# A change to a kernel

A Trainium2 kernel in raw Bass. Each change is traced through the code before it is run; then its result is given, and at the end why.

## The inputs

From the reference program:

~~~python
kernel_name = 'mk_flamingo_gated_d2_seqx_r8_79eb75'
~~~

The reference program's inputs, by name, type and shape:

~~~text
x: float32 [16, 128, 256]
ctx_2048: float32 [16, 128, 256]
g_xattn: float32 [2]
g_ffn: float32 [2]
L0_xattn_ssm_kernel: float32 [16, 256]
L0_xattn_D: float32 [16]
L0_ffn_w12: float32 [8, 256, 256]
L0_ffn_w3: float32 [8, 256, 128]
L0_ffn_router_w: float32 [8, 256]
L0_ffn_expert_bias: float32 [8]
L0_ffn_sw1: float32 [1024, 256]
L0_ffn_sw2: float32 [1024, 256]
L0_ffn_sw3: float32 [256, 1024]
L1_ffn_Wr: float32 [32, 256]
L1_ffn_br: float32 [32]
L1_ffn_W1: float32 [32, 128, 256]
L1_ffn_W2: float32 [32, 256, 128]
L1_ffn_Ws1: float32 [256, 256]
L1_ffn_Ws2: float32 [256, 256]
~~~

## The kernel

This version passes the check below. Parts that the changes do not touch are left out, as marked.

~~~python
from contextlib import ExitStack
import concourse.bass as bass
from concourse import mybir
F32 = mybir.dt.float32
F32R = mybir.dt.float32r
BF16 = mybir.dt.bfloat16
ALU = mybir.AluOpType
ACT = mybir.ActivationFunctionType
AX_X = mybir.AxisListType.X
P = 128
NB = 16
D = 256
T = NB * P
NH0, HD0 = 16, 8
NH1, HD1 = 16, 16
# ... lines 16 to 19 left out
SCALE1 = HD1 ** -0.5
ROUTE_SCALE = 2.5
BLK = 512
# ... lines 23 to 27 left out
S = 4
# ... lines 29 to 33 left out
        self.n += by
        return self.n
def ap_of(view, offset, dims):
    return bass.AP(view.tensor, view.offset + offset, [list(view.ap[0])] + dims)
def build(nc, x, ctx_win, k_blk, v_rows, g_x, g_f, kpad, d_skip, wu0, rw0, eb0, wu1, rw1, br1,
          ident_c, anti_c, identb_c, causal_c, out):
    top = ExitStack()
    with top:
        def sb(name, shape, dt=F32, ctx=top):
# ... lines 43 to 51 stand in the diff
        rstd = sb("rstd", [P, NB])
        ident = sb("ident", [P, P])
        tg = sb("tg", [P, 4])
        router = {tag: (sb(f"router_{tag}", [P, 2, E]), sb(f"router_bias_{tag}", [P, E])) for tag, E in (("f0", E0), ("f1", E1))}
        mhalf = sb("mhalf", [P, NB])
        vpe = sb("vpe", [P, NB])
        nmean = sb("neg_mean", [P, NB])
        nshift = sb("neg_mean_scaled", [P, NB])
        gates0 = nc.dram_tensor("gates0", (E0, T), F32, kind="Internal").ap()
        gates1 = nc.dram_tensor("gates1", (E1, T), F32, kind="Internal").ap()
# ... lines 62 to 72 left out
        def keep_clock(pe, bank_, n):
            for _ in range(n):
                pe.matmul(bank_[:, 0:P], ident[:], ident[:], start=True, stop=True)
        deviation_sems = {p: (sem(f"{p}_moments"), sem(f"{p}_var_ready"), sem(f"{p}_rstd_ready")) for p in ("a", "f0", "c", "f1")}
        shift_sems = {p: (sem(f"{p}_mean_negated"), sem(f"{p}_shift_ready")) for p in ("a", "c")}
        shift_sems["f1"] = shift_sems["a"]
        SHIFT0 = {"a": 0, "c": 0, "f1": 2}
        def part_of(phase, part):
            first = BPB if phase == "a" else 2 * BPB
            return slice(first, NB) if part else slice(0, first)
        def variances(dve, phase, part):
            moments_made, ready, _ = deviation_sems[phase]
            bs = part_of(phase, part)
# ... lines 86 to 88 left out
            dve.wait_ge(moments_made, part + 1)
            dve.tensor_scalar(vpe[:, bs], mv[:, bs, 1], EPS, None, ALU.add).then_inc(ready, 1)
        def deviations(pool, phase, part):
            _, ready, done = deviation_sems[phase]
            bs = part_of(phase, part)
            pool.wait_ge(ready, part + 1)
            pool.tensor_tensor(rstd[:, bs], vpe[:, bs], mhalf[:, bs], ALU.pow).then_inc(done, 1)
        def negated(dve, phase, part):
            bs = part_of(phase, part)
            dve.tensor_scalar(nmean[:, bs], mv[:, bs, 0], -1.0, None, ALU.mult).then_inc(shift_sems[phase][0], 1)
        def shifts(pool, phase, part):
            bs = part_of(phase, part)
            pool.wait_ge(shift_sems[phase][0], SHIFT0[phase] + part + 1)
            pool.wait_ge(deviation_sems[phase][2], part + 1)
            pool.tensor_tensor(nshift[:, bs], nmean[:, bs], rstd[:, bs], ALU.mult).then_inc(shift_sems[phase][1], 1)
        pa = ExitStack()
        with pa:
            NG, NQ = NB // BPB, NB
            WIN, COLS, KR = 16, 52, 4
            CW = sb("ctx_windows", [P, NG, 4, 2, 16, WIN], ctx=pa)
            KV = sb("pair_products", [P, KR, 2, 16, COLS], ctx=pa)
# ... lines 110 to 134 left out
            x_bank = bk(7)
            REDUCE_AT = {2: 0, 3: 1, 4: 2, 5: 3}
            TURN_AT = {5: 0, 6: 1}
            def acc_bank(b):
                return bk(7 if b >= NB - BPB and b % 2 else 6)[:, 0:D]
            with nc.Block() as block:
                @block.sync
                def _(sp):
                    xv = x.rearrange("(b p) d -> p b d", p=P)
                    def rows(i):
                        sp.dma_start(X[:, 4 * i:4 * i + 4, :], xv[:, 4 * i:4 * i + 4, :]).then_inc(s_x[i], 16)
                    def kernel_table(hq):
                        src = bass.AP(kpad.tensor, kpad.offset + 4 * hq * 384, [[1, P], [384, 4], [1, D]])
                        sp.dma_start(TM[:, 4 * hq:4 * hq + 4, :], src).then_inc(s_kt[hq], 16)
                    def window_quad(hq):
                        sp.dma_start(CW[:, 0, hq].rearrange("p c n w -> p (c n w)"), ctx_win[0, :, hq]).then_inc(s_cq[hq], 16)
                    def window_group(g):
                        sp.dma_start(CW[:, g].rearrange("p q c n w -> p (q c n w)"),
# ... lines 153 to 155 left out
                    rows(0)
# ... lines 157 to 159 left out
                    for i in range(1, NG):
                        rows(i)
                    for g in range(1, NG):
                        window_group(g)
                    for tag, rw, rbias in (("f0", rw0, eb0), ("f1", rw1, br1)):
                        sp.dma_start(router[tag][0][:], rw.rearrange("(c p) e -> p c e", p=P)).then_inc(s_rl, 16)
                        sp.dma_start(router[tag][1][:], rbias.partition_broadcast(P)).then_inc(s_rl, 16)
                @block.gpsimd
                def _(pool):
# ... lines 169 to 171 left out
                    def ring_free(q):
# ... lines 173 to 177 left out
                        if q >= KR:
                            pool.wait_ge(s_y, 2 * (q - KR) + 2)
                    def pairs(q):
                        ring_free(q)
                        win = CW[:, q // 4, q % 4].rearrange("p c n w -> p (c n w)")
                        dst = KV[:, q % KR].rearrange("p c n e -> p (c n e)")
# ... lines 184 to 192 left out
                    pairs(0)
                    pairs(1)
# ... lines 195 to 197 left out
                    pairs(2)
                    pairs(3)
                    for q in range(1, NQ + 1):
                        if q + 3 < NQ:
                            pairs(q + 3)
# ... lines 203 to 210 left out
                def _(act):
                    act.dma_start(ident[:], ident_c).then_inc(s_c, 16)
# ... lines 213 to 216 left out
                    def q_windows(g, half):
# ... lines 218 to 220 left out
                        src = x_bank.rearrange("p (b h i) -> p h b i", b=BPB, i=HD0)
                        for copy in range(2):
                            last = act.activation(qx[:, g % 2, half, :, :, copy, :], src, ACT.Copy)
                        last.then_inc(s_qx, 1)
                    def squares(q):
# ... lines 226 to 230 left out
                        if q >= KR:
                            act.wait_ge(s_y, 2 * (q - KR) + 2)
                        win = CW[:, g, hq].rearrange("p c n w -> p (c n) w")
                        dst = KV[:, q % KR].rearrange("p c n e -> p (c n) e")
                        act.activation(dst[:, :, 0:8], win[:, :, 3:11], ACT.Square).then_inc(s_sq, 1)
                    def normed(g):
# ... lines 237 to 240 left out
                        for j in range(BPB):
                            b = BPB * g + j
                            last = act.activation(xn[:, g % 2, j, :], X[:, b, :], ACT.Identity, bias=nshift[:, b:b + 1],
                                                  scale=rstd[:, b:b + 1])
# ... lines 245 to 254 left out
                    for q in range(NQ - KR):
                        squares(q + KR)
# ... lines 257 to 262 left out
                def _(pe):
                    def turn(g, half):
# ... lines 265 to 267 left out
                        for j in range(BPB):
                            last = pe.transpose(x_bank[:, j * P:(j + 1) * P], xn[:, g % 2, j, half * P:(half + 1) * P], ident[:])
                        last.then_inc(s_xt, 1)
                    def convolve(g, hq, half):
# ... lines 272 to 280 left out
                        for hh in range(4):
                            h = 4 * hq + hh
                            o = ap_of(bank[n % 3][:, hh // 2, :], 256 * (hh % 2), [[64, BPB], [1, COLS]])
                            def moving(c):
                                return KV[:, q % KR, c, 4 * hh:4 * hh + 4, :]
# ... lines 286 to 291 left out
                    def reduce(b):
# ... lines 293 to 296 left out
                        for half in range(2):
                            for k in range(4):
                                last = pe.matmul(acc_bank(b)[:, half * P:(half + 1) * P], Z[:, g % 2, half, j, k, :], ident[:],
                                                 start=(k == 0), stop=(k == 3), is_transpose=True, skip_group_check=True)
# ... lines 301 to 303 left out
                    keep_clock(pe, bk(6), 16)
# ... lines 305 to 317 left out
                def _(dve):
# ... lines 319 to 324 left out
                        dve.wait_ge(s_kt[hq], 16)
                        for h in range(4 * hq, 4 * hq + 4):
                            last = dve.scalar_tensor_tensor(TM[:, h, 0:P], anti[:], dbc[:, h:h + 1], TM[:, h, 0:P], ALU.mult, ALU.add)
                        last.then_inc(s_td, 1)
                    def weigh(g, hq, half):
                        n = 8 * g + 2 * hq + half
                        dve.wait_ge(s_y, n + 1)
                        if hq == 0:
# ... lines 333 to 339 stand in the diff
                            dve.tensor_tensor(ap_of(dst, 1024 * j + 32 * hq, [[8, 4], [P, 5], [1, 8]]),
                                              ap_of(src, 64 * j, [[256, 4], [11, 5], [1, 8]]),
                                              ap_of(q, 16 * j, [[64, 4], [1, 5], [1, 8]]), ALU.mult)
                            last = dve.tensor_tensor(ap_of(dst, 1024 * j + 32 * hq + 5 * P, [[8, 4], [P, 3], [1, 8]]),
                                                     ap_of(src, 64 * j + 30, [[256, 4], [-10, 3], [1, 8]]),
                                                     ap_of(q, 16 * j + 5, [[64, 4], [1, 3], [1, 8]]), ALU.mult)
                        last.then_inc(s_z, 1)
                    def residual(b):
# ... lines 348 to 366 left out
                                dve.wait_ge(s_st, st.n)
                                variances(dve, "a", 1)
                                negated(dve, "a", 1)
                            if g > 0 and r in REDUCE_AT:
                                residual(BPB * (g - 1) + REDUCE_AT[r])
                            if g == 2 and r == 6:
                                dve.wait_ge(s_sd, 2 * BPB)
                                variances(dve, "f0", 0)
# ... lines 375 to 381 stand in the diff
        KM = sb("k_blocks_sb", [P, KLR, 4 * P], ctx=pn)
        K1 = sb("k_blocks_hi", [P, KR, 4 * P], F32R, pn)
# ... lines 384 to 390 stand in the diff
        s_kl = s_cq + s_cg[0:2]
        s_vl = [s_cg[2], s_kt[0]]
        LOADED = 16
        s_cc = sem("c_causal_loaded")
        s_k1 = sem("c_k_hi_ready")
        s_k2 = sem("c_k_lo_ready")
        s_n = sem("c_normed")
        s_hi = sem("c_x_hi")
        s_lo = sem("c_x_lo")
        s_xt = sem("c_x_t")
# ... lines 401 to 423 stand in the diff
            if b >= 2:
                act.wait_ge(s_lo, b - 1)
            act.activation(xc[:, b % 2, :], X[:, b, :], ACT.Identity, bias=nshift[:, b:b + 1],
                           scale=rstd[:, b:b + 1]).then_inc(s_n, 1)
        def query_hi(act, b):
# ... lines 429 to 456 stand in the diff
            load_values(sp, 1)
        def attention_ahead_act(act, left):
            if left in (12, 11, 4):
                query_normed(act, {12: 0, 11: 1, 4: 2}[left])
            if left in (11, 10, 3):
                query_hi(act, {11: 0, 10: 1, 3: 2}[left])
            if left in (9, 8, 7, 6):
                key_hi(act, 9 - left)
            if left in (6, 3):
                query_copy(act, {6: 0, 3: 1}[left])
        def attention_ahead_pe(pe, left):
            if left in (8, 5):
                query_turned(pe, {8: 0, 5: 1}[left])
# ... lines 470 to 477 stand in the diff
        class Stage:
            pass
        tail = Stage()
        def feed_forward(pf, tag, E, U, gated, wu, gates, tgcol, route, final):
            F = Stage()
            WC = 768 if gated else 512
            LA = 1 if gated else 4
            LY = 0 if gated else 3
# ... lines 486 to 510 left out
            s_lgc = sem(f"{tag}_logits_copied")
# ... lines 512 to 546 left out
            prep = bk(3)
            os_ = ahead_scaled
            def out_turned(pe, p, s, i, dst):
# ... lines 550 to 552 left out
                for j in (2 * i, 2 * i + 1):
                    for c in range(2):
                        last = pe.transpose(dst[:, (j % 2) * D + c * P:(j % 2) * D + (c + 1) * P],
                                            os_[:, s, c, j * P:(j + 1) * P], ident[:])
                last.then_inc(s_ot, 1)
            def out_added(dve, p, s, i, src):
# ... lines 559 to 562 left out
                dve.tensor_tensor(xv, src, xv, ALU.add).then_inc(s_xa, 1)
# ... lines 564 to 567 left out
            def acc(s):
                return bank[2 + s]
# ... lines 570 to 581 left out
            def spread_bank(j):
                return bk((2, 0, 1, 3)[j])
# ... lines 584 to 602 left out
            def weights(sp, Nu):
                if Nu >= S:
                    sp.wait_ge(s_wo, Nu - S + 1)
                sp.dma_start(wraw[:, Nu % S, :], wu[Nu % U]).then_inc(s_wl[Nu % S], 16)
            def w_hi(act, Nu):
# ... lines 608 to 610 left out
                act.activation(whi[:, Nu % S, :], wraw[:, Nu % S, :], ACT.Copy).then_inc(s_wh, 1)
            def w_lo(eng, Nu):
                eng.wait_ge(s_wh, Nu + 1)
                eng.tensor_tensor(wlo[:, Nu % S, :], wraw[:, Nu % S, :], whi[:, Nu % S, :].bitcast(F32),
                                  ALU.subtract).then_inc(s_wo, 1)
            def y_lo(eng, K):
                eng.wait_ge(s_yh, K + 1)
                eng.tensor_tensor(ylo[:, K % S, :], y[:, K % S, :], yhi[:, K % S, :].bitcast(F32),
                                  ALU.subtract).then_inc(s_yl, 1)
            def router_hi(act):
                act.wait_ge(s_rl, 64)
                act.activation(rwh[:].rearrange("p c e -> p (c e)"), rwf[:].rearrange("p c e -> p (c e)"), ACT.Copy).then_inc(s_rw, 1)
            def router_lo(dve):
                dve.wait_ge(s_rw, 1)
                dve.tensor_tensor(rwl[:], rwf[:], rwh[:].bitcast(F32), ALU.subtract).then_inc(s_rw, 1)
            def normed_row(act, m, j):
                b = m * BPB + j
                act.wait_ge(shift_sems[tag][1], SHIFT0[tag] + 1)
                last = act.activation(xn[:, m % 2, j, :], X[:, b, :], ACT.Identity, bias=nshift[:, b:b + 1], scale=rstd[:, b:b + 1])
                if j == BPB - 1:
                    last.then_inc(s_n, 1)
            def transposed(pe, m, c, dst):
                pe.wait_ge(s_n, m + 1)
                for j in range(BPB):
                    last = pe.transpose(dst[:, j * P:(j + 1) * P], xn[:, m % 2, j, c * P:(c + 1) * P], ident[:])
                last.then_inc(s_t, 1)
            def x_hi(act, m, c, src):
                act.wait_ge(s_t, 2 * m + c + 1)
                act.activation(xh[:, c, m * BLK:(m + 1) * BLK], src, ACT.Copy).then_inc(s_h, 1)
            def x_lo(dve, m, c, src):
                dve.wait_ge(s_h, 2 * m + c + 1)
                tok = slice(m * BLK, (m + 1) * BLK)
                dve.tensor_tensor(xl[:, c, tok], src, xh[:, c, tok].bitcast(F32), ALU.subtract).then_inc(s_l, 1)
            def logits_t(pe, m, dst):
                pe.wait_ge(s_l, 2 * m + 2)
                tok = slice(m * BLK, (m + 1) * BLK)
# ... lines 647 to 652 left out
            def logits_t_copy(act, m, src):
# ... lines 654 to 656 left out
                act.activation(lts[:], src[0:E, :], ACT.Copy).then_inc(s_lc, 1)
            def logits(pe, m, dst):
                pe.wait_ge(s_lc, m + 1)
                for j in range(BPB):
                    last = pe.transpose(dst[:, j * E:(j + 1) * E], lts[:, j * P:(j + 1) * P], ident[0:E, 0:E])
                last.then_inc(s_lg, 1)
            def logits_copy(dve, m, src):
# ... lines 664 to 666 left out
                rt.logits(dve, src[:, 0:BPB * E].rearrange("p (b e) -> p b e", e=E),
                          slice((m % 2) * BPB, (m % 2 + 1) * BPB), s_lgc)
            def sync(sp):
                def gate_rows(K):
# ... lines 671 to 675 left out
                    sp.wait_ge(s_gst[blk % 2], 16 * (blk // 2 + 1))
                    if j >= S + SPREAD:
                        sp.wait_ge(s_gu if gated else s_yd, j - S + 1)
                    row = gates[where(K)[2] - NS:where(K)[2] - NS + 1, blk * BLK:(blk + 1) * BLK]
                    sp.dma_start(G[:, j % S, :], row.rearrange("a t -> (a t)").partition_broadcast(P)).then_inc(s_gl[j % S], 16)
                def store_gates(m):
                    sp.wait_ge(s_gc, m + 1)
                    sp.dma_start(gates[:, m * BLK:(m + 1) * BLK], gts[:, m % 2, :]).then_inc(s_gst[m % 2], 16)
                if gated:
                    for Nu in range(S):
                        weights(sp, Nu)
                for K in range(NK):
                    Nu = K // 2
                    if K % 2 == 0 and Nu + S < 2 * U:
                        weights(sp, Nu + S)
# ... lines 691 to 694 left out
                    if not final and K == NK - 16:
                        attention_loads(sp)
                if final:
                    rows = out.rearrange("(b p) d -> p b d", p=P)
                    for i in range(8):
                        sp.wait_ge(s_xa, i + 1)
                        sp.dma_start(rows[:, 2 * i:2 * i + 2, :], X[:, 2 * i:2 * i + 2, :]).then_inc(s_fin, 16)
                    sp.wait_ge(s_fin, 16 * 8)
# ... lines 703 to 713 left out
            def scalar(act):
                def hidden(K):
                    act.wait_ge(s_hg, K + 1)
                    if gated:
                        if K >= S:
                            act.wait_ge(s_yd, K - S + 1)
                        act.activation(r[:, K % S, :], bk(2 * K % 3), ACT.Silu).then_inc(s_ac, 1)
                    else:
                        act.activation(r[:, K % S, :], bk(K % 3), ACT.Relu).then_inc(s_ac, 1)
# ... lines 723 to 727 left out
                def y_hi(K):
# ... lines 729 to 736 left out
                    act.activation(yhi[:, K % S, :], y[:, K % S, :], ACT.Copy).then_inc(s_yh, 1)
                def out_scaled(p, s):
# ... lines 739 to 741 left out
                    for c in range(1 if final and p > 0 and s > 0 else 2):
                        last = act.activation(os_[:, s, c, :], acc(s)[:, c, :], ACT.Copy, scale=tg[:, tgcol:tgcol + 1])
                    last.then_inc(s_os, 1)
                def sigmoid(p):
                    act.wait_ge(s_lgc, 2 * p + 2)
# ... lines 747 to 749 left out
                def gates_t_copy(m):
# ... lines 751 to 753 left out
                    act.activation(gts[:, m % 2, :], prep[0:E, :], ACT.Copy).then_inc(s_gc, 1)
# ... lines 755 to 807 left out
            def vector(dve):
                def gated_y(K):
# ... lines 810 to 818 left out
                    dve.tensor_tensor(y[:, K % S, :], bk((2 * K + 1) % 3), (r if shared(K) else t)[:, K % S, :],
# ... lines 820 to 832 left out
                def residual(p, s, i, src):
                    out_added(dve, p, s, i, src)
                def normed(m):
# ... lines 836 to 838 left out
                    for j in range(BPB):
                        b = m * BPB + j
                        last = dve.tensor_scalar(xn[:, m % 2, j, :], X[:, b, :], mv[:, b, 0:1], rstd[:, b:b + 1],
                                                 ALU.subtract, ALU.mult)
# ... lines 843 to 924 left out
                if final:
                    for i in range(2):
                        residual(1, 0, i, bk(i))
# ... lines 928 to 930 left out
                    for i in range(2):
                        residual(1, 1, i, bk(2 + i))
            def tensor(pe):
                def h_half(K, a):
                    Nu, p, n, s = where(K)
                    o = bk((2 * K + a) % 3) if gated else bk(K % 3)
                    xs = slice(block_of(K) * BLK, (block_of(K) + 1) * BLK)
                    m = 0
                    for c in range(2):
                        wc = slice(a * D + c * P, a * D + (c + 1) * P)
                        for w_, x_ in ((whi, xh), (whi, xl), (wlo, xh)):
                            last = pe.matmul(o, w_[:, Nu % S, wc], x_[:, c, xs], start=(m == 0), stop=(m == 5))
# ... lines 943 to 959 left out
                def o_prod(K):
                    Nu, p, n, s = where(K)
                    pe.wait_ge(s_yl, K + 1)
                    if n == 0:
                        if p > 0:
                            pe.wait_ge(s_os, s + 1)
                        elif gated:
                            pe.wait_ge(s_lgc, s + 1)
                        else:
                            tail.banks_read(pe, s)
                    for c in range(2):
                        wc = slice(WC - D + c * P, WC - D + (c + 1) * P)
                        for m, (w_, y_) in enumerate(((whi, yhi), (whi, ylo), (wlo, yhi))):
                            last = pe.matmul(acc(s)[:, c, :], w_[:, Nu % S, wc], y_[:, K % S, :],
                                             start=(n == 0 and m == 0), stop=(n == U - 1 and m == 2), skip_group_check=True)
                    last.then_inc(s_od, 1)
                def gates_t(m):
# ... lines 977 to 979 left out
                    for j in range(BPB):
                        last = pe.transpose(prep[0:E, j * P:(j + 1) * P], gt[:, (m % 2) * BPB + j, :], ident[:])
                    last.then_inc(s_gT, 1)
                def gate_spread(K):
# ... lines 984 to 989 left out
                    for j in range(BPB):
                        row = gt[:, s * BPB + j, n - NS:n - NS + 1].broadcast_to((P, P))
                        last = pe.transpose(spread_bank(nth_routed(K))[:, j * P:(j + 1) * P], row, ident[:])
                    last.then_inc(s_gb, 1)
                if gated:
                    keep_clock(pe, bk(0), 10)
                    for c in range(2):
                        transposed(pe, 0, c, prep_bank(0, c))
                    keep_clock(pe, bk(0), 12)
# ... lines 999 to 1013 left out
                for K in range(NK):
# ... lines 1015 to 1019 left out
                    if final and K == NK - 2:
                        pe.wait_ge(s_xa, 4)
                        for i in range(2):
                            out_turned(pe, 1, 0, i, bk(i))
                    if K in prep_at:
                        m, stage = prep_at[K]
                        if stage == "t0":
# ... lines 1027 to 1030 left out
                            else:
                                pe.wait_ge(s_lgc, 3)
# ... lines 1033 to 1055 left out
                if final:
                    for i in range(2):
                        out_turned(pe, 1, 1, i, bk(2 + i))
# ... lines 1059 to 1070 left out
            F.s_l, F.s_lc, F.s_lgc, F.s_rw = s_l, s_lc, s_lgc, s_rw
# ... lines 1072 to 1082 left out
        class Route0:
# ... lines 1084 to 1095 left out
            def logits(self, dve, src, bs, ready):
                dve.tensor_copy(self.lg[:, bs, :], src).then_inc(ready, 1)
            def gates(self, dve):
                def step(ins):
                    dve.wait_ge(self.st.sem, self.st.up(ins))
                step(dve.tensor_tensor(self.pd[:, :, 0:E0], self.sc[:], self.bias[:].unsqueeze(1).broadcast_to((P, 2 * BPB, E0)), ALU.add))
# ... lines 1102 to 1104 left out
                step(dve.tensor_reduce(self.sm[:], self.wt[:], AX_X, ALU.add))
                step(dve.tensor_scalar(self.sm[:], self.sm[:], 1e-9, None, ALU.add))
                step(dve.reciprocal(self.rc[:], self.sm[:]))
            def scaled(self, dve, ready):
                dve.tensor_tensor(self.gt[:], self.wt[:], self.rc[:].unsqueeze(2).broadcast_to((P, 2 * BPB, E0)),
                                  ALU.mult).then_inc(ready, 1)
        class Route1:
# ... lines 1112 to 1129 left out
            def logits(self, dve, src, bs, ready):
                dve.tensor_tensor(self.lg[:, bs, :], src, self.bias[:].unsqueeze(1).broadcast_to((P, BPB, E1)), ALU.add).then_inc(ready, 1)
            def gates(self, dve):
# ... lines 1133 to 1159 left out
                step(dve.tensor_reduce(self.sm[:], self.wt[:], AX_X, ALU.add))
                step(dve.tensor_scalar(self.sm[:], self.sm[:], 1e-20, None, ALU.add))
                step(dve.reciprocal(self.rc[:], self.sm[:]))
                step(dve.tensor_tensor(self.wt[:], self.wt[:], self.rc[:].unsqueeze(2).broadcast_to((P, 2 * BPB, E1)), ALU.mult))
# ... lines 1164 to 1168 left out
        f1 = feed_forward(pg, "f1", E1, U1, False, wu1, gates1, 3, Route1, True)
        pc = ExitStack()
        with pc:
            nmax = sb("max", [P, DR, 4], ctx=pc)
            Ds = sb("shifted_scores", [P, DR, 4, P], ctx=pc)
            PT = sb("probs_t", [P, PR, 4 * P], ctx=pc)
# ... lines 1175 to 1177 left out
            table = sb("exp_table", [P, 1], ctx=pc)
            s_m = sem("c_max")
            s_d = sem("c_shifted")
            s_tt = sem("c_turned")
            s_e = sem("c_exp")
            s_oe = sem("c_out_t_copied")
            s_ot = sem("c_out_ready")
            s_rc = sem("c_inverse_ready")
# ... lines 1186 to 1212 stand in the diff
                pe.wait_ge(s_e, n + 1)
                if t == 0:
                    pe.wait_ge(s_vl[b % 2], LOADED + 16 * (b // 2 + 1))
                    if b > 0:
                        pe.wait_ge(s_oe, b)
                for g in range(4):
                    last = pe.matmul(o_bank[32 * g:32 * g + 32, t * P:(t + 1) * P], V[:, b % 2, 4 * t + g, :],
                                     PT[:, n % PR, g * P:(g + 1) * P], start=True, stop=True, skip_group_check=True)
                last.then_inc(s_pv, 1)
            def out_rows(pe, b):
                pe.wait_ge(s_oe, b + 1)
                if b > 0:
                    pe.wait_ge(s_sc, b)
                for t in range(4):
                    last = pe.transpose(row_bank[:, t * P:(t + 1) * P], oT[:, t, :], ident[:])
                last.then_inc(s_ot, 1)
# ... lines 1229 to 1234 stand in the diff
            def out_copy(act, b):
                act.wait_ge(s_pv, 4 * b + 4)
                if b > 0:
                    act.wait_ge(s_ot, b)
                act.activation(oT[:].rearrange("p t q -> p (t q)"), o_bank, ACT.Copy).then_inc(s_oe, 1)
            def inverse(dve, b):
                dve.wait_ge(s_ot, b + 1)
                dve.reciprocal(rden[:], row_bank.rearrange("p (h d) -> p h d", d=32)[:, :, HD1]).then_inc(s_rc, 1)
            def scaled(dve, b):
                dve.wait_ge(s_rc, b + 1)
                dve.tensor_tensor(ov[:].rearrange("p (h d) -> p h d", d=HD1),
                                  row_bank.rearrange("p (h d) -> p h d", d=32)[:, :, 0:HD1],
                                  rden[:].unsqueeze(2).broadcast_to((P, NH1, HD1)), ALU.mult).then_inc(s_sc, 1)
# ... lines 1248 to 1252 left out
                dve.bn_stats(stats[:, b, :], X[:, b, :]).then_inc(s_sd, 1)
            def last_rows(dve):
                inverse(dve, NB - 1)
                scaled(dve, NB - 1)
                residual(dve, NB - 1)
                moments(dve, NB - 1)
            tail.out_copy, tail.values, tail.out_rows = out_copy, values, out_rows
            tail.last_rows, tail.banks_read, tail.s_sd = last_rows, banks_read, s_sd
# ... lines 1261 to 1270 stand in the diff
                @block.gpsimd
# ... lines 1272 to 1279 stand in the diff
                            deviations(pool, "c", 1)
                            shifts(pool, "c", 1)
                        if n == 4 * 10:
                            deviations(pool, "f1", 0)
                            shifts(pool, "f1", 0)
                        if n >= NQ - 2:
                            f1.w_lo(pool, n - NQ + 2)
                    f1.gpsimd(pool)
                @block.tensor
                def _(pe):
                    pe.wait_ge(s_cc, 32)
# ... lines 1291 to 1294 left out
                    for n in range(NQ):
                        b, t = n // 4, n % 4
                        turned(pe, n)
                        if n + 2 < NQ:
# ... lines 1299 to 1301 left out
                        if n < NQ - 1:
# ... lines 1303 to 1306 left out
                        if n == 51:
                            pe.wait_ge(f1.s_l, 2)
                        if n == 55:
                            pe.wait_ge(f1.s_lgc, 1)
# ... lines 1311 to 1314 left out
                        if n in (50, 58):
                            pe.wait_ge(f1.s_l, {50: 1, 58: 3}[n])
                        if n == 54:
                            pe.wait_ge(f1.s_lc, 1)
                        if t == 2 and b > 0:
                            out_rows(pe, b - 1)
                        if n in (48, 56):
                            pe.wait_ge(s_sc, b - 1)
                            f1.transposed(pe, b // 2 - 6, 0, row_bank)
                        if n in (49, 57):
                            pe.wait_ge(s_qt, b + 2)
                            f1.transposed(pe, b // 2 - 6, 1, x_bank)
                        if n == 52:
                            pe.wait_ge(s_sc, b - 1)
                            pe.wait_ge(f1.s_rw, 2)
                            f1.logits_t(pe, 0, row_bank)
                        if n == 54:
                            pe.wait_ge(s_qt, b + 2)
                            f1.logits(pe, 0, x_bank)
                        if n == 60:
                            f1.logits_t(pe, 1, x_bank)
                        if n == 62:
                            f1.logits(pe, 1, x_bank)
                    f1.tensor(pe)
                @block.scalar
                def _(act):
                    def probs(n):
# ... lines 1342 to 1348 stand in the diff
                        if t == 0 and b > 0:
                            out_copy(act, b - 1)
                        probs(n)
                        if t == 0 and b > 0 and b + 1 < NB:
                            query_copy(act, b + 1)
                        if n in (49, 57):
                            f1.x_hi(act, b // 2 - 6, 0, row_bank)
                        if n in (50, 58):
                            f1.x_hi(act, b // 2 - 6, 1, x_bank)
                        if n in (53, 61):
                            f1.logits_t_copy(act, b // 2 - 6, {53: row_bank, 61: x_bank}[n])
                        if 42 <= n < 50:
                            f1.normed_row(act, (n - 42) // 4, (n - 42) % 4)
                        if n == 40:
# ... lines 1363 to 1370 stand in the diff
                            query_hi(act, b + 3)
                    f1.scalar(act)
                @block.vector
# ... lines 1374 to 1386 stand in the diff
                    for n in range(NQ):
                        b, t = n // 4, n % 4
                        if n + 1 < NQ:
                            maxima(n + 1)
                        if t == 3 and b > 0:
                            inverse(dve, b - 1)
                        if t == 0 and b > 1:
                            moments(dve, b - 2)
                        if n + 1 < NQ:
# ... lines 1396 to 1402 left out
                        if n in (50, 58):
                            f1.x_lo(dve, b // 2 - 6, 0, row_bank)
                        if n in (51, 59):
                            f1.x_lo(dve, b // 2 - 6, 1, x_bank)
                        if n in (55, 63):
                            f1.logits_copy(dve, b // 2 - 6, x_bank)
# ... lines 1409 to 1411 left out
                        if n == 30:
                            f1.constants(dve)
                        if n == 44:
                            f1.router_lo(dve)
                        if n == 4 * 10 - 2:
                            dve.wait_ge(s_sd, 2 * BPB)
                            variances(dve, "f1", 0)
                            negated(dve, "f1", 0)
                    moments(dve, NB - 2)
                    f1.vector(dve)
        pg.close()
        pn.close()
def kernel(**inputs):
    import numpy as np
    import concourse.bacc as bacc
    from concourse.bass_utils import run_bass_kernel_spmd
    a = {k: np.asarray(v) for k, v in inputs.items()}
    x = a["x"].reshape(T, D)
    c = a["ctx_2048"].reshape(T, D)
# ... lines 1431 to 1440 stand in the diff
    values = values.reshape(NB, P, NH1 * 32)
    kpad = np.zeros((NH0, 384), np.float32)
    kpad[:, P - 1:P - 1 + D] = a["L0_xattn_ssm_kernel"]
    def chunks(w):
        return w.T.reshape(2, P, P).transpose(1, 0, 2).reshape(P, 2 * P)
    sw1, sw2, sw3 = a["L0_ffn_sw1"], a["L0_ffn_sw2"], a["L0_ffn_sw3"]
    w12, w3 = a["L0_ffn_w12"], a["L0_ffn_w3"]
    wu0 = [np.concatenate([chunks(sw1[s:s + P]), chunks(sw2[s:s + P]), sw3[:, s:s + P].T], 1) for s in range(0, 1024, P)]
    wu0 += [np.concatenate([chunks(w12[e][:P]), chunks(w12[e][P:]), w3[e].T], 1) for e in range(E0)]
    W1, W2, Ws1, Ws2 = a["L1_ffn_W1"], a["L1_ffn_W2"], a["L1_ffn_Ws1"], a["L1_ffn_Ws2"]
    wu1 = [np.concatenate([chunks(Ws1[s:s + P]), Ws2[:, s:s + P].T], 1) for s in range(0, 256, P)]
    wu1 += [np.concatenate([chunks(W1[e]), W2[e].T], 1) for e in range(E1)]
    p = np.arange(P)
    bf16 = mybir.dt.np(BF16)
    arrays = {
        "x": x, "ctx_win": windows, "k_blk": blocks, "v_rows": values,
        "g_x": a["g_xattn"], "g_f": a["g_ffn"], "kpad": kpad, "d_skip": a["L0_xattn_D"],
        "wu0": np.stack(wu0), "rw0": a["L0_ffn_router_w"].T, "eb0": a["L0_ffn_expert_bias"],
        "wu1": np.stack(wu1), "rw1": a["L1_ffn_Wr"].T, "br1": a["L1_ffn_br"],
        "ident_c": np.eye(P, dtype=np.float32),
        "anti_c": np.ascontiguousarray(np.eye(P, dtype=np.float32)[::-1]),
        "identb_c": np.eye(P, dtype=np.float32).astype(bf16),
        "causal_c": np.tile(np.where(p[None, :] > p[:, None], -1e30, 0.0), (1, 4)).reshape(P, 4, P).astype(bf16),
# ... lines 1464 to 1466 left out
    for name, v in arrays.items():
        v = np.ascontiguousarray(v)
# ... lines 1469 to 1473 left out
    return r.results[0]["out_y"].reshape(NB, P, D)
~~~

## The check

Each version is built for the chip and then run in the instruction-level simulator with its race detector on. The run must end, and the outputs must be finite and agree with the reference within bounds. A version can fail by a data race, a semaphore race, a deadlock, NaN or inf, wrong values, a read of memory that it has not written, or a refusal by the build. The simulator fills memory that was never written with NaN and refuses most reads of bytes that still belong to an earlier tile. The race detector takes semaphore waits and drains, with what follows from them, as order. Queue order serves between TensorE's matmuls and transposes, except in the row-tile case below; on another engine it does not order a compute instruction's write after an earlier compute instruction's read, whatever the distance. It also counts as data races, when nothing orders them, two engines on one PSUM bank and 32-partition quadrant, reads included; two matmuls from different row tiles of one tiling mode into one bank and quadrant; and two Pool instructions in which different Q7 cores both read or both write the same 16 partitions, the cores being counted from each operand's start partition. A wait on an engine's compute instruction covers its earlier compute instructions. Most reads of SBUF or PSUM bytes last written under another tensor's name are refused, padding included.

## Change 1, to the kernel above

~~~diff
--- before.py
+++ after.py
@@ -43,9 +43,10 @@
             return ctx.enter_context(nc.sbuf_tensor(name, shape, dt))
         def sem(name):
             return top.enter_context(nc.semaphore(name))
-        bank = [top.enter_context(nc.psum_tensor(f"bank{i}", [P, 2, 512], F32)) for i in range(4)]
+        psum = top.enter_context(nc.psum_tensor("psum", [P, 8, 512], F32))
+        bank = [psum[:, 2 * i:2 * i + 2, :] for i in range(4)]
         def bk(i):
-            return bank[i // 2][:, i % 2, :]
+            return psum[:, i, :]
         X = sb("X", [P, NB, D])
         stats = sb("stats", [P, NB, 6])
         mv = sb("mv", [P, NB, 2])
@@ -333,7 +334,7 @@
                             dve.wait_ge(s_qx, 2 * g + half + 1)
                             if g >= 2:
                                 dve.wait_ge(s_ac, BPB * (g - 1))
-                        src = bank[n % 3][:].rearrange("p a f -> p (a f)")
+                        src = bank[n % 3].rearrange("p a f -> p (a f)")
                         q = qx[:, g % 2, half, 4 * hq:4 * hq + 4].rearrange("p h b d i -> p (h b d i)")
                         dst = Z[:, g % 2, half].rearrange("p b k f -> p (b k f)")
                         for j in range(BPB):
@@ -375,7 +376,7 @@
                     for j in range(BPB):
                         residual(NB - BPB + j)
         pn = ExitStack()
-        KLR, KR, SR, DR, PR = 6, 4, 3, 3, 3
+        KLR, KR, SR, DR, PR = 6, 4, 2, 3, 3
         NQ = 4 * NB
         causal = sb("causal", [P, 4, P], BF16, pn)
         identb = sb("identb", [P, P], BF16, pn)
@@ -384,7 +385,7 @@
         K2 = sb("k_blocks_lo", [P, KR, 4 * P], F32R, pn)
         V = sb("v_slot", [P, 2, NH1, 32], ctx=pn)
         xc = sb("xn_c", [P, 2, D], ctx=pn)
-        xs = sb("xn_split", [P, 2, 4, 2, 64], F32R, pn)
+        xs = sb("xn_split", [P, 2, 4, 4, 2, HD1], F32R, pn)
         Q1 = sb("q_split_t", [P, 2, 4, P], F32R, pn)
         ahead_scaled = sb("out_scaled", [P, 2, 2, BLK], ctx=pn)
         s_sh = shift_sems["c"][1]
@@ -401,23 +402,23 @@
         s_qt = sem("c_q_ready")
         s_s = sem("c_scores")
         s_pv = sem("c_quads_done")
-        x_bank = bk(3)
-        def load_keys(sp, n):
-            if n >= KLR:
-                sp.wait_ge(s_k2, n - KLR + 1)
-            sp.dma_start(KM[:, n % KLR, :], k_blk[n]).then_inc(s_kl[n % KLR], 16)
+        x_bank = bk(5)
+        def load_keys(sp, m):
+            if m >= KLR:
+                sp.wait_ge(s_k2, m - KLR + 1)
+            sp.dma_start(KM[:, m % KLR, :], k_blk[m]).then_inc(s_kl[m % KLR], 16)
         def load_values(sp, b):
             if b >= 2:
                 sp.wait_ge(s_pv, 4 * (b - 2) + 4)
             sp.dma_start(V[:, b % 2].rearrange("p h d -> p (h d)"), v_rows[b]).then_inc(s_vl[b % 2], 16)
-        def key_hi(act, n):
-            act.wait_ge(s_kl[n % KLR], LOADED + 16 * (n // KLR + 1))
-            if n >= KR:
-                act.wait_ge(s_s, n - KR + 1)
-            act.activation(K1[:, n % KR, :], KM[:, n % KLR, :], ACT.Copy).then_inc(s_k1, 1)
-        def key_lo(pool, n):
-            pool.wait_ge(s_k1, n + 1)
-            pool.tensor_tensor(K2[:, n % KR, :], KM[:, n % KLR, :], K1[:, n % KR, :].bitcast(F32),
+        def key_hi(act, m):
+            act.wait_ge(s_kl[m % KLR], LOADED + 16 * (m // KLR + 1))
+            if m >= KR:
+                act.wait_ge(s_s, 2 * (m - KR) + 2)
+            act.activation(K1[:, m % KR, :], KM[:, m % KLR, :], ACT.Copy).then_inc(s_k1, 1)
+        def key_lo(pool, m):
+            pool.wait_ge(s_k1, m + 1)
+            pool.tensor_tensor(K2[:, m % KR, :], KM[:, m % KLR, :], K1[:, m % KR, :].bitcast(F32),
                                ALU.subtract).then_inc(s_k2, 1)
         def query_normed(act, b):
             act.wait_ge(s_sh, b // (2 * BPB) + 1)
@@ -429,28 +430,30 @@
             act.wait_ge(s_n, b + 1)
             if b >= 2:
                 act.wait_ge(s_xt, b - 1)
-            act.activation(xs[:, b % 2, :, 0, :], xc[:, b % 2, :].rearrange("p (q f) -> p q f", q=4),
+            act.activation(xs[:, b % 2, :, :, 0, :], xc[:, b % 2, :].rearrange("p (q h f) -> p q h f", q=4, h=4),
                            ACT.Copy).then_inc(s_hi, 1)
         def query_lo(pool, b):
             pool.wait_ge(s_hi, b + 1)
-            pool.tensor_tensor(xs[:, b % 2, :, 1, :], xc[:, b % 2, :].rearrange("p (q f) -> p q f", q=4),
-                               xs[:, b % 2, :, 0, :].bitcast(F32), ALU.subtract).then_inc(s_lo, 1)
+            pool.tensor_tensor(xs[:, b % 2, :, :, 1, :], xc[:, b % 2, :].rearrange("p (q h f) -> p q h f", q=4, h=4),
+                               xs[:, b % 2, :, :, 0, :].bitcast(F32), ALU.subtract).then_inc(s_lo, 1)
+        def query_bank(b):
+            return bk(3 if b < 2 else 5)
         def query_turned(pe, b):
             pe.wait_ge(s_lo, b + 1)
             if b > 0:
                 pe.wait_ge(s_qt, b)
             for t in range(4):
-                last = pe.transpose(x_bank[:, t * P:(t + 1) * P],
-                                    xs[:, b % 2, t].rearrange("p s f -> p (s f)").bitcast(F32), ident[:])
+                last = pe.transpose(query_bank(b)[:, t * P:(t + 1) * P],
+                                    xs[:, b % 2, t].rearrange("p h s f -> p (h s f)").bitcast(F32), ident[:])
             last.then_inc(s_xt, 1)
         def query_copy(act, b):
             act.wait_ge(s_xt, b + 1)
             if b >= 2:
                 act.wait_ge(s_s, 4 * (b - 1))
-            act.activation(Q1[:, b % 2].rearrange("p t q -> p (t q)"), x_bank, ACT.Copy, scale=SCALE1).then_inc(s_qt, 1)
+            act.activation(Q1[:, b % 2].rearrange("p t q -> p (t q)"), query_bank(b), ACT.Copy, scale=SCALE1).then_inc(s_qt, 1)
         def attention_loads(sp):
-            for n in range(KLR):
-                load_keys(sp, n)
+            for m in range(KLR):
+                load_keys(sp, m)
             sp.dma_start(causal[:], causal_c).then_inc(s_cc, 16)
             sp.dma_start(identb[:], identb_c).then_inc(s_cc, 16)
             load_values(sp, 0)
@@ -470,8 +473,8 @@
         def attention_ahead_pool(pool):
             query_lo(pool, 0)
             query_lo(pool, 1)
-            for n in range(KR):
-                key_lo(pool, n)
+            for m in range(KR):
+                key_lo(pool, m)
             query_lo(pool, 2)
         s_wl = [sem(f"w_loaded{i}") for i in range(S)]
         s_gl = [sem(f"g_loaded{i}") for i in range(S)]
@@ -1186,27 +1189,40 @@
             s_sc = sem("c_out_scaled")
             s_xd = sem("c_residual")
             s_sd = sem("c_moments_done")
-            def s_bank(n):
-                return bk(n % SR)
+            def s_half(n, a):
+                return psum[:, 2 * (n % SR) + a, 0:2 * P]
+            def s_quad(n):
+                return psum[:, 2 * (n % SR):2 * (n % SR) + 2, 0:2 * P].rearrange("p a (h k) -> p a h k", k=P)
             o_bank, row_bank = bk(6), bk(7)
-            def turn_bank(n):
-                return bk(4 + n % 2)
+            turn_bank = bk(4)
             def scores(pe, n):
                 b, t = n // 4, n % 4
+                if n == 0:
+                    pe.wait_ge(s_cc, 32)
                 if n >= SR:
                     pe.wait_ge(s_d, n - SR + 1)
-                pe.matmul(s_bank(n), identb[:], causal[:].rearrange("p h k -> p (h k)"), start=True, stop=False)
-                pe.wait_ge(s_k2, n + 1)
                 if t == 0:
                     pe.wait_ge(s_qt, b + 1)
-                pe.matmul(s_bank(n), Q1[:, b % 2, t, :], K1[:, n % KR, :], start=False, stop=False)
-                pe.matmul(s_bank(n), Q1[:, b % 2, t, :], K2[:, n % KR, :], start=False, stop=True).then_inc(s_s, 1)
+                if n == 1:
+                    pe.wait_ge(s_qt, 2)
+                if n % 2 == 0:
+                    pe.wait_ge(s_k2, n // 2 + 1)
+                for a in range(2):
+                    pe.matmul(s_half(n, a), identb[:], causal[:, 2 * a:2 * a + 2, :].rearrange("p h k -> p (h k)"),
+                              start=True, stop=False)
+                for part in (K1, K2):
+                    for a in range(2):
+                        rows = slice(64 * a, 64 * a + 64)
+                        last = pe.matmul(s_half(n, a), Q1[rows, b % 2, t, :],
+                                         part[rows, n // 2 % KR, n % 2 * 2 * P:(n % 2 + 1) * 2 * P],
+                                         start=False, stop=(part is K2))
+                last.then_inc(s_s, 1)
             def turned(pe, n):
                 pe.wait_ge(s_d, n + 1)
-                if n >= 2:
-                    pe.wait_ge(s_e, n - 1)
+                if n >= 1:
+                    pe.wait_ge(s_e, n)
                 for g in range(4):
-                    last = pe.transpose(turn_bank(n)[:, g * P:(g + 1) * P], Ds[:, n % DR, g, :], ident[:])
+                    last = pe.transpose(turn_bank[:, g * P:(g + 1) * P], Ds[:, n % DR, g, :], ident[:])
                 last.then_inc(s_tt, 1)
             def values(pe, n):
                 b, t = n // 4, n % 4
@@ -1229,6 +1245,7 @@
             def banks_read(pe, s):
                 if s == 0:
                     pe.wait_ge(s_e, NQ)
+                    pe.wait_ge(f1.s_lgc, 2)
                 else:
                     pe.wait_ge(s_oe, NB)
                     pe.wait_ge(s_sc, NB)
@@ -1261,10 +1278,11 @@
             with nc.Block() as block:
                 @block.sync
                 def _(sp):
-                    for n in range(KLR, NQ):
-                        load_keys(sp, n)
-                        if n % 4 == 0 and n // 4 >= 2:
-                            load_values(sp, n // 4)
+                    for m in range(KLR, NQ // 2):
+                        load_keys(sp, m)
+                        if m % 2 == 1:
+                            load_values(sp, m // 2 - 1)
+                    load_values(sp, NB - 1)
                     for Nu in range(S):
                         f1.weights(sp, Nu)
                     f1.sync(sp)
@@ -1272,8 +1290,8 @@
                 def _(pool):
                     for n in range(NQ):
                         b, t = n // 4, n % 4
-                        if n + KR < NQ:
-                            key_lo(pool, n + KR)
+                        if n % 2 == 0 and n // 2 + KR < NQ // 2:
+                            key_lo(pool, n // 2 + KR)
                         if t == 3 and b + 3 < NB:
                             query_lo(pool, b + 3)
                         if n == 4:
@@ -1342,7 +1360,7 @@
                         act.wait_ge(s_tt, n + 1)
                         if n >= PR:
                             act.wait_ge(s_pv, n - PR + 1)
-                        act.activation(PT[:, n % PR, :], turn_bank(n), ACT.Exp).then_inc(s_e, 1)
+                        act.activation(PT[:, n % PR, :], turn_bank, ACT.Exp).then_inc(s_e, 1)
                     act.activation(table[:], tg[:, 0:1], ACT.Exp)
                     for n in range(NQ):
                         b, t = n // 4, n % 4
@@ -1363,8 +1381,8 @@
                             f1.router_hi(act)
                         if n >= NQ - 4:
                             f1.w_hi(act, n - NQ + 4)
-                        if n + KR < NQ:
-                            key_hi(act, n + KR)
+                        if n % 2 == 0 and n // 2 + KR < NQ // 2:
+                            key_hi(act, n // 2 + KR)
                         if t == 2 and b + 3 < NB:
                             query_normed(act, b + 3)
                         if t == 3 and b + 3 < NB:
@@ -1374,13 +1392,13 @@
                 def _(dve):
                     def maxima(n):
                         dve.wait_ge(s_s, n + 1)
-                        dve.tensor_reduce(nmax[:, n % DR, :], s_bank(n).rearrange("p (h k) -> p h k", k=P), AX_X, ALU.max).then_inc(s_m, 1)
+                        dve.tensor_reduce(nmax[:, n % DR, :], s_quad(n), AX_X, ALU.max).then_inc(s_m, 1)
                     def shifted(n):
                         dve.wait_ge(s_m, n + 1)
                         if n >= DR:
                             dve.wait_ge(s_tt, n - DR + 1)
-                        dve.tensor_tensor(Ds[:, n % DR], s_bank(n).rearrange("p (h k) -> p h k", k=P),
-                                          nmax[:, n % DR, :].unsqueeze(2).broadcast_to((P, 4, P)), ALU.subtract).then_inc(s_d, 1)
+                        dve.tensor_tensor(Ds[:, n % DR].rearrange("p (a h) k -> p a h k", a=2), s_quad(n),
+                                          nmax[:, n % DR, :].rearrange("p (a h) -> p a h", a=2).unsqueeze(3).broadcast_to((P, 2, 2, P)), ALU.subtract).then_inc(s_d, 1)
                     maxima(0)
                     shifted(0)
                     f0.out_added(dve, 1, 0, 0, o_bank)
@@ -1431,10 +1449,11 @@
     windows = c.reshape(4, BPB, NH0, HD0, D)[:, :, :, (5 + np.arange(16)) % HD0, ::-1].reshape(4, BPB, 4, 4, 16, 2, P)
     windows = windows.transpose(0, 6, 2, 5, 3, 1, 4).reshape(4, P, 4, 512)
     heads = c.reshape(NB, P, 4, 4, HD1).transpose(0, 2, 3, 4, 1)
-    blocks = np.zeros((NB, 4, 2, 4, HD1, 4, P), np.float32)
-    for h in range(4):
-        blocks[:, :, :, h, :, h, :] = heads[:, :, None, h]
-    blocks = blocks.reshape(NB * 4, P, 4 * P)
+    blocks = np.zeros((NB * 2, 2, 2, 2, 2, HD1, 2, P), np.float32)
+    pairs = heads.reshape(NB * 2, 2, 2, 2, HD1, P)
+    for h in range(2):
+        blocks[:, :, :, h, :, :, h, :] = pairs[:, :, :, h, None]
+    blocks = blocks.transpose(0, 2, 3, 4, 5, 1, 6, 7).reshape(NB * 2, P, 4 * P)
     values = np.zeros((NB, P, NH1, 32), np.float32)
     values[:, :, :, :HD1] = c.reshape(NB, P, NH1, HD1)
     values[:, :, :, HD1] = 1.0
~~~

### Trace

1. The hunks, in order.
- PSUM becomes one tensor `psum` [P, 8, 512]; `bank[i]` and `bk(i)` are views of the same banks.
- `weigh`: `src` drops `[:]`.
- `SR` goes from 3 to 2.
- `xs` becomes [P, 2, 4, 4, 2, 16], same bytes.
- `x_bank` moves from bank 3 to bank 5; key loads, `key_hi`, `key_lo` count pairs m; `key_hi` waits `s_s >= 2(m-KR)+2`.
- Query split becomes (head, hi/lo, 16); `query_bank(b)` is bank 3 for b<2, otherwise bank 5.
- Two loop renames.
- `s_half`, `s_quad` use banks 2(n%2)+a, columns 0:256; `turn_bank` is bank 4 alone; `scores` uses K=64 matmuls on rows 0:64 and 64:128; `turned` waits `s_e >= n`.
- `banks_read(0)` adds `f1.s_lgc >= 2`.
- SP loop runs m=6..31; value loads are replaced.
- Pool and ACT key work runs on even n only.
- `probs`, `maxima`, `shifted` use the new views.
- Host `blocks` gets a new layout, 32 blocks.

2. Layout. Are the partitions of Q1 and the key blocks matched? The transpose of `xs[:, b%2, t]` as "(h s f)" puts partition = 32h + 16s + f, so rows 64a..64a+63 hold heads 2a, 2a+1. `heads` is (b, t, head, f, key); `pairs` is (m, n%2, a, h, f, key) with m = 2b + t//2 = n//2. `blocks` before the transpose is (m, n%2, a, h, s, f, h', key), filled where h = h', broadcast over s. The transpose gives partitions (a, h, s, f) = 128 and columns (n%2, h', key) = 512. `part[rows, n//2 % KR, n%2*256 : +256]` selects this. Output column block h' of `s_half(n, a)` is head 2a+h', and `s_quad` reads (a, h) in the order of `Ds` and `nmax`. All four `causal` slices are equal tiles. Values agree.

3. Accumulation flags. Each `s_half(n, a)` is its own bank, opened by the mask matmul with `start=True` over 128 partitions, then two adds. No other group shares the bank, so no bits are cleared mid-group.

4. Row tiles. a=0 starts at partition 0 and a=1 at partition 64: two row tiles of the 64-row mode. For n=0 they write banks 0 and 1; n=1 banks 2 and 3; n=63 banks 2 and 3. Row tile a only ever writes banks of parity a. The mask, the transposes and `values` contract over 128 rows, a different mode. The Trainium skill, "PSUM — Partial Sum Buffer", forbids different row tiles in one bank at once, which no pair here does, and states that matmuls start and complete in program order. Do the 64-row matmuls meet another 64-row writer? f1's `logits` transposes use `ident[0:E, 0:E]` from partition 0, with E = 32 rows and so another mode; in this loop they go into bank 5, outside banks 0 to 3. No conflict.

5. Score banks against DVE. `scores(n)` waits `s_d >= n-1`, the end of `shifted(n-2)`, last reader of the same pair. `maxima(n)` waits `s_s >= n+1`. For n=2: `s_d >= 1`, banks 0, 1 free. Bank 3 is new to scores and holds queries 0 and 1: `if n == 1: pe.wait_ge(s_qt, 2)` precedes the first write. `query_copy(1)` is issued at `left == 3` in the ahead part, so the count 2 is reachable. f0's hidden products, `prep` and `acc(0)` use banks 0 to 5; the main block is a new `nc.Block()`, and the lines that place f0's tail and `scores(0)`, `scores(1)` (1291 to 1294, 1303 to 1306) are left out.

6. Bank 4. `turned(n)` waits `s_e >= n`, so `probs(n-1)` has read it; `probs(n)` waits `s_tt >= n+1`. Can ACT block before `probs(n-1)` on something PE issues after `turned(n)`? Among ACT's waits after `probs(n-2)` are: `query_copy(b+1)` at t=0 on `s_xt >= b+2`; `query_hi(b+3)` at t=3 on `s_xt >= b+2`; `key_hi`; `out_copy`. PE blocks at `turned(4b+2)` until ACT passes `query_copy(b+1)`. The position of `query_turned` is left out. Printed lines `if n in (49, 57): pe.wait_ge(s_qt, b+2)` at t=1 agree with the transpose coming before trip 4b+1. `out_copy(b-1)` at n=4b precedes `probs(4b)` and needs `s_pv >= 4b`; PE waits for it in `values(4b)` (`s_oe >= b`) and in `turned(4b+1)`. The passing `turned(4b+2)` gave one trip more; the placement of `values` is left out, with `n < NQ-1` and the tail export of `values` pointing to a lag of at most one trip, which fits.

7. f1 hand-offs. `x_hi` at ACT trip 49 follows `probs(49)` and needs `transposed` at PE trip 48; trip 50 needs PE trip 49; `logits_t_copy` at 53 and 61 needs PE trips 52 and 60. All are earlier than the `turned` that would block. `normed_row` for m=1 ends at ACT trip 49, before PE trip 56. PE trip 48 needs m=0, finished at ACT trip 45. PE trip 54 waits `s_lc >= 1`, from ACT trip 53, which needs only `turned(53)`. No cycle.

8. Keys. `key_hi(m)` for m=4 at n=0 waits `s_s >= 2`, the end of `scores(1)`, last reader of slot 0; m=31 at n=54 waits `s_s >= 56`, `scores(55)`, pair 27, slot 3. `scores(n+1)` is issued at trip n-1 under the `n + 2 < NQ` lookahead, before `turned(n+1)`. `key_lo` overwrites K2 behind `s_k1 >= m+1`, which carries that wait. `scores` on even n waits `s_k2 >= n/2+1`; odd n follows on the PE queue. `load_keys(m)` waits `s_k2 >= m-5`, covering both readers of the KM slot. `s_kl` targets 16 + 16(m//6+1) match one DMA per slot per round.

9. Value loads. m=7 gives b=2, m=9 gives b=3, m=31 gives 14, then 15: each once, in order. Does SP's wait `s_pv >= 4(b-2)+4` hold back a needed key? `load_values(2)` waits `s_pv >= 4`; behind it is key 8, wanted by ACT at n=8. In general b follows m=2b+3, the wait needs `values(4b-5)`, and key 2b+4 is wanted at n=4b. `values(4b-5)` needs only `probs(4b-5)`, earlier. `load_keys(2b+3)` needs `key_lo(2b-3)`, issued at n=4b-14. Free of cycles.

10. Bank 5. It now holds queries b>=2 and f1's `x_bank` data with the same waits that guarded bank 3; `query_turned(2)` waits `s_qt >= 2`. After the loop, f1's `acc(0)` is banks 4 and 5; `banks_read(0)` waits `s_e >= 64` for bank 4 and `f1.s_lgc >= 2` for the `logits_copy` at n=63. f1's early use of banks 0 to 3 follows `turned(63)`, which waits `s_d >= 64`. f0's last reads of banks 4 and 5 against `turned(0)` and `query_turned(2)`: bank 4 was first written there before too; bank 5's first write sits in left-out lines.

11. Operands. `s_quad` and the broadcast have three free dims; `xs` slices have three free dims, step 1 inside. DVE takes one PSUM input, read by one engine at a time. Pool touches SBUF only, starting at partition 0. Both matmul operands start at the same partition, 0 or 64. Whether F32R is accepted on a 64-row tile, the Trainium skill does not say. `xs` is fully written by `query_hi` and `query_lo` before its transpose.

12. Weighing. No printed line gives a certain fault. What remains is possible only: a refusal of 64-row F32R matmuls, or an ordering at f0's tail on bank 5 in left-out lines. The riskiest new access is the first score write into bank 3, closed by `if n == 1: pe.wait_ge(s_qt, 2)`. The forecast is a pass.

Verdict before the run: it passes the check (chance of passing: 66 in 100).

### Result

The version passed the check. It also gave the right result on a Trainium2 chip.

## Why change 1 passed

A near version failed with a data race:

~~~text
PsumBankConflict: PSUM bank conflict (core 0): PE WRITE(bank0) and the earlier PE WRITE(bank0) both use PSUM bank 0, partitions 0-31, and nothing orders them: the earlier instruction is PE instruction #1656 and engine PE is only synchronized with PE instructions through #1654. PSUM collision: two Tensor Engine matmuls from different row tiles (stationary operands at SBUF partitions 0 and 32, tiling mode 32x128) write the same PSUM bank quadrant (partitions 0-127 and 0-127) without ordering. The PE array runs different row tiles of one tiling mode concurrently; on trn2 this is NRT error 1004 (PSUM_COLLISION) at 4 or more fp32 columns per matmul and silently wrong sums at 1-2 columns.
[cut]
~~~

From that version to this one (the hunks that bear on the fault; 15 others are left out):

~~~diff
--- before.py
+++ after.py
@@ -44,7 +44,8 @@
         def sem(name):
             return top.enter_context(nc.semaphore(name))
-        bank = [top.enter_context(nc.psum_tensor(f"bank{i}", [P, 2, 512], F32)) for i in range(4)]
+        psum = top.enter_context(nc.psum_tensor("psum", [P, 8, 512], F32))
+        bank = [psum[:, 2 * i:2 * i + 2, :] for i in range(4)]
         def bk(i):
-            return bank[i // 2][:, i % 2, :]
+            return psum[:, i, :]
         X = sb("X", [P, NB, D])
         stats = sb("stats", [P, NB, 6])
@@ -1187,30 +1190,38 @@
             s_xd = sem("c_residual")
             s_sd = sem("c_moments_done")
-            def s_bank(n):
-                return bk(n % SR)
+            def s_half(n, a):
+                return psum[:, 2 * (n % SR) + a, 0:2 * P]
+            def s_quad(n):
+                return psum[:, 2 * (n % SR):2 * (n % SR) + 2, 0:2 * P].rearrange("p a (h k) -> p a h k", k=P)
             o_bank, row_bank = bk(6), bk(7)
-            def turn_bank(n):
-                return bk(4 + n % 2)
+            turn_bank = bk(4)
             def scores(pe, n):
                 b, t = n // 4, n % 4
+                if n == 0:
+                    pe.wait_ge(s_cc, 32)
                 if n >= SR:
                     pe.wait_ge(s_d, n - SR + 1)
-                pe.matmul(s_bank(n), identb[:], causal[:].rearrange("p h k -> p (h k)"), start=True, stop=False)
                 if t == 0:
-                    pe.wait_ge(s_k2, b + 1)
                     pe.wait_ge(s_qt, b + 1)
+                if n == 1:
+                    pe.wait_ge(s_qt, 2)
+                if n % 2 == 0:
+                    pe.wait_ge(s_k2, n // 2 + 1)
+                for a in range(2):
+                    pe.matmul(s_half(n, a), identb[:], causal[:, 2 * a:2 * a + 2, :].rearrange("p h k -> p (h k)"),
+                              start=True, stop=False)
                 for part in (K1, K2):
-                    for h in range(4):
-                        rows = slice(32 * h, 32 * h + 32)
-                        last = pe.matmul(s_bank(n)[:, h * P:(h + 1) * P], Q1[rows, b % 2, t, :],
-                                         part[rows, b % KR, t * P:(t + 1) * P], start=False, stop=(part is K2),
-                                         skip_group_check=True)
+                    for a in range(2):
+                        rows = slice(64 * a, 64 * a + 64)
+                        last = pe.matmul(s_half(n, a), Q1[rows, b % 2, t, :],
+                                         part[rows, n // 2 % KR, n % 2 * 2 * P:(n % 2 + 1) * 2 * P],
+                                         start=False, stop=(part is K2))
                 last.then_inc(s_s, 1)
             def turned(pe, n):
                 pe.wait_ge(s_d, n + 1)
-                if n >= 2:
-                    pe.wait_ge(s_e, n - 1)
+                if n >= 1:
+                    pe.wait_ge(s_e, n)
                 for g in range(4):
-                    last = pe.transpose(turn_bank(n)[:, g * P:(g + 1) * P], Ds[:, n % DR, g, :], ident[:])
+                    last = pe.transpose(turn_bank[:, g * P:(g + 1) * P], Ds[:, n % DR, g, :], ident[:])
                 last.then_inc(s_tt, 1)
             def values(pe, n):
~~~

The riskiest new code is the row-tiled matmul in `scores`: `Q1[rows, b % 2, t, :]` with `rows = slice(64 * a, 64 * a + 64)` makes two row tiles, issued back to back with no wait. The rule comes from the check and the Trainium skill, "PSUM — Partial Sum Buffer": different row tiles of one tiling mode must not write one bank and quadrant at once; queue order does not separate them. The line that keeps it right is `return psum[:, 2 * (n % SR) + a, 0:2 * P]`. Tile 0 writes only banks 0 and 2, tile 1 only banks 1 and 3.

The near version used `rows = slice(32 * h, 32 * h + 32)` and wrote `s_bank(n)[:, h * P:(h + 1) * P]`: four row tiles into disjoint columns of one bank. Its message names this: stationary operands at partitions 0 and 32, mode 32x128, bank 0, likely h = 0 and h = 1 of the `K1` pass. The message gives error 1004 on trn2 from 4 columns up; these have 128. The starting kernel filled one bank with 128-row matmuls, which queue order covers.

Four score banks take bank 3 from the query transposes; `if n == 1: pe.wait_ge(s_qt, 2)` orders that reuse.

The trace in hindsight. Step 4 decided it: `s_half(n, a)` gives each 64-row tile banks of its own parity. Step 5 closed the reuse of bank 3. Steps 5, 6 and 10 rested on left-out lines: the first `scores` calls, the place of `query_turned` and `values`, and f0's tail against bank 5. The lag of `values` in step 6 was a guess. The pass settles these for the check: no deadlock and no unordered access to bank 5. The build and the chip run settle step 11's doubt: F32R matmuls on 64-row tiles at partitions 0 and 64 were accepted and gave the right result.

To carry over. When a change slices matmul operands into 32- or 64-row tiles, list the PSUM bank that each row tile writes and check that no two tiles of one mode share a bank and quadrant without a wait or an explicit drain; disjoint columns do not separate them. Then check each bank taken over for this against its earlier reader's semaphore.
